# Forward pass of a four-layer graph neural network over 20000 edges

A Trainium2 kernel in raw Bass, and a series of changes to it. Each change is traced through the code, then its result is given.

`rank_edges` turns the edges into one-hot rows, compares and counts them with the tensor engine in PSUM, and lets the vector engine derive each edge's slot; `write_records` scatters the records through a ring of eight with indirect DMAs. `edge_pass` gathers table rows by indirect DMA into a ring of four and sums them into blocks of 128 nodes with one-hot matmuls that alternate between two PSUM slots. `node_stage` takes the ten node blocks through normalisation, transposes, dense matmuls and stores, also with two slots. Every engine has its own instruction stream in a block, often with the first iteration peeled off the loop, and semaphores with running counts order the streams. Between stages, `give_back` clears the semaphores and ends with a barrier of all engines.

## The inputs

The reference program's inputs, by name, type and shape:

~~~text
x: float32 [1250, 512]
src: int32 [20000]
dst: int32 [20000]
edge_type_2: int32 [20000]
edge_type_8: int32 [20000]
edge_weight: float32 [20000]
L0_gnn_W: float32 [512, 1024]
L0_gnn_b: float32 [512]
L1_gnn_W: float32 [512, 512]
L1_gnn_a_src: float32 [8, 64]
L1_gnn_a_dst: float32 [8, 64]
L1_gnn_et_emb: float32 [8, 8]
L1_gnn_ln_gamma: float32 [512]
L1_gnn_ln_beta: float32 [512]
L2_gnn_W_self: float32 [512, 512]
L2_gnn_W_neigh: float32 [512, 512]
L2_gnn_bias: float32 [512]
L2_gnn_gamma: float32 [512]
L2_gnn_beta: float32 [512]
L3_gnn_basis1: float32 [30, 512, 512]
L3_gnn_att1: float32 [2, 30]
L3_gnn_gate_w1: float32 [2, 512, 1]
L3_gnn_root1: float32 [512, 512]
L3_gnn_bias1: float32 [512]
L3_gnn_basis2: float32 [30, 512, 512]
L3_gnn_att2: float32 [2, 30]
L3_gnn_gate_w2: float32 [2, 512, 1]
L3_gnn_root2: float32 [512, 512]
L3_gnn_bias2: float32 [512]
~~~

## The kernel

This version passes the check below. Parts that the changes do not touch are left out, as marked.

~~~python
import concourse.bass as bass
from concourse import mybir
from contextlib import ExitStack
import numpy as np
F32, BF16, I32 = mybir.dt.float32, mybir.dt.bfloat16, mybir.dt.int32
ALU, ACT, AX = mybir.AluOpType, mybir.ActivationFunctionType, mybir.AxisListType
P = 128
N, E, D = 1250, 20000, 512
NB = -(-N // P)
NP = NB * P
EP, T = 125, 160
GT = 16
HI, LO = NP // 32, 32
KO = HI + LO
PAIRS = E // 256 + NB
SLOTS = 2 * PAIRS
ROWS = SLOTS * P
RC = 8
LOC, COL1, COL2, COL3, COL4, ROW = 0, 1, 2, 3, 4, 7
H, DH = 8, 64
def stage_semaphores(nc, ctx, name):
    taken = []
    def give_back():
        nc.clear_and_free_semaphores(taken)
        nc.all_engine_barrier(sem_only=True)
    ctx.callback(give_back)
    def sem(what):
        taken.append(nc.alloc_semaphore(name=f"{name}_{what}_{nc.next_id()}"))
        return taken[-1]
    return sem
def chain(eng, sem):
    count = [0]
    def link(ins):
        count[0] += 1
        ins.then_inc(sem, 1)
        eng.wait_ge(sem, count[0])
    return link
def constants():
    m = np.arange(HI)
    c = {}
    c["ident"] = np.eye(P)
    e = np.arange(P)
    c["earlier"] = (e[None, :] < e[:, None]) * 1.0
    c["iota_hi"] = np.tile(np.arange(HI), (P, 1))
    c["iota_lo"] = np.tile(np.arange(LO), (P, 1))
    c["iota_p"] = np.tile(np.arange(P), (P, 1))
    c["pair_start"] = np.tile(np.arange(PAIRS) * 256, (P, 1))
    def rows40(a):
        out = np.zeros((P, a.shape[1]))
        out[:HI] = a
        return out
    c["same_block"] = rows40((m[:, None] // 4 == m[None, :] // 4) * 1.0)
    c["lower_in_block"] = rows40(((m[:, None] // 4 == m[None, :] // 4) & (m[:, None] < m[None, :])) * 1.0)
# ... lines 54 to 62 left out
CONSTS, CAT = constants()
class Const:
    def __init__(self, tile, tileb):
        self.t, self.b = tile, tileb
    def f(self, name, parts=P):
        a, b = CAT[name]
        return self.t[0:parts, a:b]
def rank_edges(nc, name, C, identb, key, fields, rec, pair_block, row_major):
    with ExitStack() as ctx:
        sb = lambda n, s, d: ctx.enter_context(nc.sbuf_tensor(f"{name}_{n}", s, d))
# ... lines 73 to 90 left out
        with ExitStack() as c1:
            sem = stage_semaphores(nc, c1, name)
            pt = c1.enter_context(nc.psum_tensor(f"{name}_pT", [KO, 2, 8, 128], BF16))
            pc = c1.enter_context(nc.psum_tensor(f"{name}_pC", [HI, GT, LO], F32))
            pe_ = c1.enter_context(nc.psum_tensor(f"{name}_pE", [EP, 4, 4, 128], F32))
# ... lines 96 to 101 left out
            def _(v):
# ... lines 103 to 108 left out
                for f, iota, a, n in ((hif, "iota_hi", 0, HI), (lof, "iota_lo", HI, LO)):
                    nc.vector.tensor_tensor(
                        onehot[:, :, a:a + n],
                        C.f(iota, EP).unsqueeze(1).to_broadcast([EP, T, n]),
                        f[:, :].unsqueeze(2).to_broadcast([EP, T, n]), ALU.is_equal,
                    ).then_inc(onehots_ready, 1)
                with v.Fori(0, T // GT) as g:
                    for u in range(GT):
                        if u % 4 == 0:
                            v.wait_ge(compared, g * 4 + (u // 4 + 1))
                        v.wait_ge(ranked, g * GT + max(u - 3, 0))
                        nc.vector.scalar_tensor_tensor(
                            eqtmp[:, u % 4, :], pe_[:, u // 4, u % 4, 0:EP], 2.0,
                            C.f("earlier", EP)[:, 0:EP], ALU.is_equal, ALU.mult,
                            accum_out=rankin[:, bass.ds(g * GT + u, 1)]).then_inc(ranked, 1)
            @block.tensor
            def _(pe):
                pe.wait_ge(onehots_ready, 2)
                with pe.Fori(0, T // GT) as g:
                    pe.wait_ge(moved, g * 3)
                    for u in range(GT):
                        ins = nc.tensor.transpose(
                            pt[:, u // 8, u % 8, 0:EP],
                            onehot[:, bass.ds(g * GT + u, 1), :].rearrange("p a n -> p (a n)"),
                            identb[0:EP, 0:EP])
                        if u % 8 == 7:
                            ins.then_inc(transposed, 1)
                    for u in range(GT):
                        oh = onehot[:, bass.ds(g * GT + u, 1), :].rearrange("p a n -> p (a n)")
                        ins = nc.tensor.matmul(pc[:, u, :], oh[:, 0:HI], oh[:, HI:KO],
                                               start=True, stop=True)
                    ins.then_inc(counted, 1)
                    pe.wait_ge(moved, g * 3 + 2)
                    pe.wait_ge(ranked, g * GT)
                    for u in range(GT):
                        oh = onehotT[:, bass.ds(g * GT + u, 1), :].rearrange("p a n -> p (a n)")
                        ins = nc.tensor.matmul(pe_[:, u // 4, u % 4, 0:EP], oh, oh, start=True, stop=True)
                        if u % 4 == 3:
                            ins.then_inc(compared, 1)
            @block.scalar
            def _(act):
                with act.Fori(0, T // GT) as g:
                    for w in range(2):
                        act.wait_ge(transposed, g * 2 + (w + 1))
                        nc.scalar.copy(
                            onehotT[:, bass.ds(g * GT + w * 8, 8), :], pt[:, w, :, 0:EP]).then_inc(moved, 1)
                    act.wait_ge(counted, g + 1)
                    nc.scalar.copy(cnt[:, :, bass.ds(g * GT, GT)].rearrange("p l t -> p t l"),
                                   pc[:, :, :]).then_inc(moved, 1)
        with ExitStack() as c1:
            sem = stage_semaphores(nc, c1, name)
            ps = c1.enter_context(nc.psum_tensor(f"{name}_pS", [HI, 4], F32))
            pp = c1.enter_context(nc.psum_tensor(f"{name}_pP", [1, PAIRS], F32))
            pg = c1.enter_context(nc.psum_tensor(f"{name}_pG", [EP, 2, GT, LO], F32))
# ... lines 163 to 168 left out
            def _(v):
# ... lines 170 to 172 left out
                nc.vector.tensor_tensor_scan(flat(inc), flat(cnt),
                                             small[:, 1:2].to_broadcast([HI, LO * T]), 0.0,
                                             ALU.add, ALU.add).then_inc(tot_ready, 1)
                v.wait_ge(summed, 1)
                link(nc.vector.tensor_scalar(smalli[:, 0:1], ps[:, 0:1], 255.0, None, ALU.add))
# ... lines 178 to 192 left out
                with v.Fori(0, T // GT // 2) as g:
                    for w in range(2):
                        v.wait_ge(gathered, g * 2 + (w + 1))
                        nc.vector.tensor_tensor(tmp[:, :, :], pg[:, w, :, :],
                                                onehot[:, bass.ds(g * 2 * GT + w * GT, GT), HI:KO],
                                                ALU.mult).then_inc(taken, 1)
                        v.wait_ge(taken, g * 2 + (w + 1))
                        nc.vector.tensor_reduce(rankto[:, bass.ds(g * 2 * GT + w * GT, GT)], tmp[:, :, :],
                                                AX.X, ALU.add).then_inc(s_red, 1)
                        v.wait_ge(s_red, g * 2 + (w + 1))
                link(nc.vector.tensor_tensor(ki[:, :], rankto[:, :], rankin[:, :], ALU.add))
# ... lines 204 to 215 left out
                for col, f in fields:
                    link(nc.vector.tensor_copy(rec[:, :, col], f))
            @block.tensor
            def _(pe):
                pe.wait_ge(tot_ready, 1)
                total = inc[:, LO - 1, T - 1:T]
                nc.tensor.matmul(ps[:, 0:1], C.f("same_block", HI), total, start=True, stop=True
                                 ).then_inc(summed, 1)
                pe.wait_ge(pads_ready, 1)
                nc.tensor.matmul(ps[:, 1:2], C.f("lower_in_block", HI), total, start=True, stop=True)
                nc.tensor.matmul(ps[:, 2:3], C.f("first_of_lower_block", HI), small[:, 2:3],
                                 start=True, stop=True).then_inc(summed, 1)
                pe.wait_ge(pairs_ready, 1)
                nc.tensor.matmul(pp[:, :], C.f("block_head", HI), atleast[:, :], start=True, stop=True
                                 ).then_inc(summed, 1)
                pe.wait_ge(prefix_ready, 1)
                with pe.Fori(0, T // GT // 2) as g:
                    for w in range(2):
                        pe.wait_ge(taken, g * 2 + (w - 1) if w else g * 2)
                        for u in range(GT):
                            t = g * 2 * GT + (w * GT + u)
                            oh = onehotT[0:HI, bass.ds(t, 1), :].rearrange("p a n -> p (a n)")
                            nc.tensor.matmul(pg[:, w, u, :], oh, prea[:, :, bass.ds(t, 1)].rearrange("p l a -> p (l a)"),
                                             start=True, stop=False)
                            ins = nc.tensor.matmul(pg[:, w, u, :], oh, preb[:, :, bass.ds(t, 1)].rearrange("p l a -> p (l a)"),
                                                   start=False, stop=True)
                        ins.then_inc(gathered, 1)
def write_records(nc, name, rec, table, fill):
    RING = 8
    with ExitStack() as ctx:
        sem = stage_semaphores(nc, ctx, name)
        ring = ctx.enter_context(nc.sbuf_tensor(f"{name}_rec_ring", [EP, RING, RC], F32))
        filled, copied = sem("table_filled"), sem("rec_copied")
        checked = sem("checked")
        written = [sem(f"rec_written{k}") for k in range(RING)]
        block = ctx.enter_context(nc.Block())
        @block.sync
        def _(sp):
            sp.dma_start(table.rearrange("(p s) c -> p (s c)", p=P),
                         fill[:, :].rearrange("p (s c) -> p s c", c=RC).rearrange("p s c -> p (s c)")).then_inc(filled, 16)
            sp.wait_ge(filled, 16)
        @block.gpsimd
        def _(pool):
            pool.wait_ge(filled, 16)
            with pool.Fori(0, T // RING) as i:
                for k in range(RING):
                    pool.wait_ge(written[k], i * 16)
                    nc.gpsimd.tensor_copy(ring[:, k, :],
                                          rec[:, bass.ds(i * RING + k, 1), :].rearrange("p a c -> p (a c)")
                                          ).then_inc(copied, 1)
                    pool.wait_ge(copied, i * RING + (k + 1))
                    pool.sem_inc(checked, 1)
                    pool.indirect_dma_start(table, bass.IndirectOffsetOnAxis(ring[:, k, ROW:ROW + 1].bitcast(I32), 0),
                                            ring[:, k, :], None).then_inc(written[k], 16)
            for k in range(RING):
                pool.wait_ge(written[k], T // RING * 16)
def wait(eng, sem, value):
    if isinstance(value, int) and value <= 0:
        return
    eng.wait_ge(sem, value)
def peeled(eng, n, body):
    body(0)
    with eng.Fori(1, n) as i:
        body(i)
def flat(ap):
    return ap.rearrange("p a n -> p (a n)")
RINGP = 4
BODYP = 8
NSTEP = PAIRS // BODYP
def edge_pass(nc, name, C, tables, idx, loc, pair_block, acc, kind, weight=None, side=None):
    nt = len(tables)
    ns = {"weighted": H, "counted": 1}.get(kind, 0)
    with ExitStack() as ctx:
        sb = lambda n, s, d: ctx.enter_context(nc.sbuf_tensor(f"{name}_{n}", s, d))
# ... lines 290 to 293 left out
        ps = ctx.enter_context(nc.psum_tensor(f"{name}_ps", [P, 2, D], F32))
        psn = ctx.enter_context(nc.psum_tensor(f"{name}_psn", [P, 2, D], F32)) if ns else None
# ... lines 296 to 301 left out
        @block.gpsimd
        def _(pool):
            def step(i):
                for half in range(2):
                    for q in range(RINGP):
                        wait(pool, got[q], (i * 2 + (half - 1)) * (32 * nt))
                    for t in range(nt):
                        ins = nc.gpsimd.tensor_copy(idxr[:, t, half, :],
                                                    idx[t][:, bass.ds(i * 16 + half * 8, 8)])
                    ins.then_inc(idx_copied, 1)
                    pool.wait_ge(idx_copied, i * 2 + (half + 1))
                    for q in range(RINGP):
                        wait(pool, summed, i * BODYP + (half * 4 + q - 3))
                        pool.sem_inc(sent, 1)
                        for s in range(2):
                            for t in range(nt):
                                pool.indirect_dma_start(
                                    rows[:, q, s, t, :], None, tables[t],
                                    bass.IndirectOffsetOnAxis(idxr[:, t, half, q * 2 + s:q * 2 + s + 1], 0),
                                ).then_inc(got[q], 16)
            peeled(pool, NSTEP, step)
        @block.vector
        def _(v):
            link_sem = zeroed
            nc.vector.memset(acc[:, :, :], 0.0).then_inc(zeroed, 1)
            if ns:
                nc.vector.memset(side[:, :, :], 0.0).then_inc(zeroed, 1)
            if kind == "counted":
                nc.vector.memset(ones[:, :], 1.0).then_inc(zeroed, 1)
            v.wait_ge(zeroed, 1 + (ns > 0) + (kind == "counted"))
            def accumulate(i, m):
                j1 = i * BODYP + (m + 1)
                b = v.value_load(pair_block[0:1, bass.ds(i * BODYP + m, 1)], min_val=0, max_val=NB - 1)
                v.wait_ge(summed, j1)
                wait(v, added, i * BODYP + m)
                a = flat(acc[:, bass.ds(b, 1), :])
                nc.vector.tensor_tensor(a, ps[:, m % 2, :], a, ALU.add).then_inc(added, 1)
                if ns:
                    wait(v, nadded, i * BODYP + m)
                    a = flat(side[:, bass.ds(b, 1), :])
                    nc.vector.tensor_tensor(a, psn[:, m % 2, 0:ns], a, ALU.add).then_inc(nadded, 1)
            def step(i):
                for m in range(BODYP):
                    wait(v, summed, i * BODYP + (m - 1))
                    nc.vector.tensor_tensor(
                        ohr[:, m % 2, :, :],
# ... lines 348 to 351 left out
                    if kind == "relu_sum":
                        v.wait_ge(got[q], (i * 2 + (m // 4 + 1)) * (32 * nt))
                        nc.vector.tensor_tensor(rows[:, q, :, 0, :], rows[:, q, :, 0, :],
                                                rows[:, q, :, 1, :], ALU.add).then_inc(msg_ready, 1)
                    if kind == "weighted":
                        v.wait_ge(got[q], (i * 2 + (m // 4 + 1)) * (32 * nt))
# ... lines 358 to 367 left out
        if kind == "relu_sum":
            @block.scalar
            def _(act):
                def step(i):
                    for m in range(BODYP):
                        act.wait_ge(msg_ready, i * BODYP + (m + 1))
                        r = rows[:, m % RINGP, :, 0, :]
                        nc.scalar.activation(r, r, ACT.Relu).then_inc(relu_done, 1)
                peeled(act, NSTEP, step)
        @block.tensor
        def _(pe):
            pe.wait_ge(zeroed, 1 + (ns > 0) + (kind == "counted"))
            def step(i):
                for m in range(BODYP):
                    j1 = i * BODYP + (m + 1)
# ... lines 383 to 388 left out
                    else:
                        pe.wait_ge(got[q], (i * 2 + (m // 4 + 1)) * (32 * nt))
                    wait(pe, added, i * BODYP + (m - 1))
                    if ns:
                        wait(pe, nadded, i * BODYP + (m - 1))
                    for s in range(2):
                        ins = nc.tensor.matmul(ps[:, m % 2, :], ohr[:, m % 2, s, :], rows[:, q, s, 0, :],
# ... lines 396 to 403 left out
def layer_stats(link, nc, v, act_sem, dve_sem, src, S, n):
    for b in range(NB):
        link(nc.vector.bn_stats(S["bn"][:, b, :], src[:, b, :]))
        link(nc.vector.bn_aggr(S["mv"][:, b, :], S["bn"][:, b, :]))
    nc.vector.tensor_scalar(S["var"][:, :], S["mv"][:, :, 1], 1e-5, None, ALU.add).then_inc(dve_sem, 1)
    v.wait_ge(act_sem, n)
    link(nc.vector.reciprocal(S["rstd"][:, :], S["sd"][:, :]))
def node_stage(nc, name, C, X, acc, S, pre, n_stats, weights, norm_src, save, gate=None):
    nw = len(weights)
    with ExitStack() as ctx:
        sb = lambda n, s, d: ctx.enter_context(nc.sbuf_tensor(f"{name}_{n}", s, d))
        sem = stage_semaphores(nc, ctx, name)
        xn = sb("x_block", [P, 2, D], F32)
        xt = sb("xT_block", [P, 2, 4, P], F32)
        yr = sb("y_ring", [P, 2, nw, D], F32)
        tmp = sb("tmp", [P, D], F32)
        gates = sb("gates", [P, 2, 2], F32)
        pt = ctx.enter_context(nc.psum_tensor(f"{name}_pT", [P, 4, P], F32))
        py = ctx.enter_context(nc.psum_tensor(f"{name}_pY", [P, 2, nw, D], F32))
        pgate = ctx.enter_context(nc.psum_tensor(f"{name}_pGate", [P, 2, 2], F32)) if gate is not None else None
        s_dve, s_var, s_sd, pre_done = sem("dve_chain"), sem("var_ready"), sem("sd_ready"), sem("pre_done")
        normed, saved, transposed, xcopied = sem("normed"), sem("saved"), sem("transposed"), sem("xcopied")
        multiplied, dve_out, act_out, s_tmp = sem("multiplied"), sem("dve_out"), sem("act_out"), sem("s_tmp")
        gated = sem("gated")
        stored = [sem(f"stored{k}") for k in range(2)]
        on_dve = [w for w, (_, kind, _) in enumerate(weights) if kind in ("bias_table", "bias_keep")]
        on_act = [w for w, (_, kind, _) in enumerate(weights) if kind in ("table", "gated", "attend")]
        tabled = [w for w, (_, kind, _) in enumerate(weights) if kind != "bias_keep"]
        attend = [w for w, (_, kind, _) in enumerate(weights) if kind == "attend"]
        n_dve = len(on_dve) + len(attend)
        block = ctx.enter_context(nc.Block())
        @block.vector
        def _(v):
            link = chain(v, s_dve)
            if pre:
                pre(link, v, s_var, s_sd)
            def norm(b, k):
                wait(v, transposed, b - 1)
                wait(v, saved, b - 1)
                if norm_src is not None:
                    nc.vector.tensor_scalar(xn[:, k, :], flat(norm_src[:, bass.ds(b, 1), :]),
                                            S["mv"][:, bass.ds(b, 1), 0], S["rstd"][:, bass.ds(b, 1)],
                                            ALU.subtract, ALU.mult).then_inc(normed, 1)
                else:
                    nc.vector.tensor_copy(xn[:, k, :], flat(X[:, bass.ds(b, 1), :])).then_inc(normed, 1)
                v.wait_ge(normed, b + 1)
                if save:
                    nc.vector.tensor_copy(flat(X[:, bass.ds(b, 1), :]), xn[:, k, :]).then_inc(saved, 1)
                else:
                    v.sem_inc(saved, 1)
            def finish(b, k, rounds):
                v.wait_ge(multiplied, b + 1)
                if set(on_dve) & set(tabled):
                    wait(v, stored[k], rounds * (16 * len(tabled)))
                for w in on_dve:
                    _, kind, (bias, keep) = weights[w]
                    o = yr[:, k, w, :] if kind == "bias_table" else flat(keep[:, bass.ds(b, 1), :])
                    ins = nc.vector.tensor_tensor(o, py[:, k, w, :], bias, ALU.add)
                if on_dve:
                    ins.then_inc(dve_out, 1)
                for w in attend:
                    v.wait_ge(act_out, b + 1)
                    for n, (vec, est) in enumerate(weights[w][2]):
                        wait(v, s_tmp, b * 4 + 2 * n)
                        nc.vector.tensor_tensor(tmp[:, :], yr[:, k, w, :], vec, ALU.mult).then_inc(s_tmp, 1)
                        v.wait_ge(s_tmp, b * 4 + (2 * n + 1))
                        nc.vector.tensor_reduce(flat(est[:, bass.ds(b, 1), :]),
                                                tmp[:, :].rearrange("p (h d) -> p h d", h=H),
                                                AX.X, ALU.add).then_inc(s_tmp, 1)
                    v.wait_ge(s_tmp, b * 4 + 4)
                    v.sem_inc(dve_out, 1)
            def step(i):
                for k in range(2):
                    norm(i * 2 + k, k)
                    if k or not isinstance(i, int):
                        finish(i * 2 + (k - 1), 1 - k, i if k else i - 1)
            peeled(v, NB // 2, step)
            finish(NB - 1, 1, NB // 2 - 1)
        @block.tensor
        def _(pe):
            def turn(b, k):
                pe.wait_ge(normed, b + 1)
                wait(pe, xcopied, b)
                for c in range(4):
                    ins = nc.tensor.transpose(pt[:, c, :], xn[:, k, c * P:(c + 1) * P], C.f("ident"))
                ins.then_inc(transposed, 1)
            def multiply(b, k):
                pe.wait_ge(xcopied, b + 1)
                if n_dve:
                    wait(pe, dve_out, b - 1)
                wait(pe, act_out, b - 1)
                for w in range(nw):
                    for c in range(4):
                        ins = nc.tensor.matmul(py[:, k, w, :], xt[:, k, c, :], weights[w][0][:, c, :],
                                               start=c == 0, stop=c == 3)
                if gate is not None:
                    wait(pe, gated, b)
                    for c in range(4):
                        ins = nc.tensor.matmul(pgate[:, k, :], xt[:, k, c, :], gate[:, c, :],
                                               start=c == 0, stop=c == 3)
                ins.then_inc(multiplied, 1)
            def step(i):
                for k in range(2):
                    turn(i * 2 + k, k)
                    if k or not isinstance(i, int):
                        multiply(i * 2 + (k - 1), 1 - k)
            peeled(pe, NB // 2, step)
            multiply(NB - 1, 1)
        @block.scalar
        def _(act):
# ... lines 514 to 516 left out
            def copy_x(b, k):
                act.wait_ge(transposed, b + 1)
                wait(act, multiplied, b - 1)
                nc.scalar.copy(xt[:, k, :, :], pt[:, :, :]).then_inc(xcopied, 1)
            def finish(b, k, rounds):
                act.wait_ge(multiplied, b + 1)
                if gate is not None:
                    nc.scalar.activation(gates[:, k, :], pgate[:, k, :], ACT.Sigmoid).then_inc(gated, 1)
                    act.wait_ge(gated, b + 1)
                if on_act:
                    wait(act, stored[k], rounds * (16 * len(tabled)))
                for w in on_act:
                    _, kind, extra = weights[w]
                    scale = gates[:, k, extra:extra + 1] if kind == "gated" else 1.0
                    ins = nc.scalar.activation(yr[:, k, w, :], py[:, k, w, :], ACT.Copy, scale=scale)
                ins.then_inc(act_out, 1)
            def step(i):
                for k in range(2):
                    copy_x(i * 2 + k, k)
                    if k or not isinstance(i, int):
                        finish(i * 2 + (k - 1), 1 - k, i if k else i - 1)
            peeled(act, NB // 2, step)
            finish(NB - 1, 1, NB // 2 - 1)
        @block.sync
        def _(sp):
            with sp.Fori(0, NB // 2) as i:
                for k in range(2):
                    b = i * 2 + k
                    rows = sp.snap(b * P)
                    if n_dve:
                        sp.wait_ge(dve_out, b + 1)
                    sp.wait_ge(act_out, b + 1)
                    for w in tabled:
                        sp.dma_start(S["targets"][w][bass.ds(rows, P), :], yr[:, k, w, :]).then_inc(stored[k], 16)
            for k in range(2):
                sp.wait_ge(stored[k], NB // 2 * 16 * len(tabled))
def transpose_weights(nc, name, C, pairs):
    n = len(pairs)
    with ExitStack() as ctx:
        sem = stage_semaphores(nc, ctx, name)
        raw = ctx.enter_context(nc.sbuf_tensor(f"{name}_raw", [P, 2, 4, D], F32))
        pt = ctx.enter_context(nc.psum_tensor(f"{name}_pT", [P, 2, 4, P], F32))
# ... lines 559 to 562 left out
        def _(sp):
            for m, (w, _) in enumerate(pairs):
                wait(sp, turned, (m - 1) * 4)
                sp.dma_start(raw[:, m % 2, :, :], w.rearrange("(c p) i -> p c i", p=P)).then_inc(loaded[m % 2], 16)
            for k in range(min(n, 2)):
                sp.wait_ge(loaded[k], (n + 1 - k) // 2 * 16)
        @block.tensor
        def _(pe):
            for m in range(n):
                pe.wait_ge(loaded[m % 2], (m // 2 + 1) * 16)
                for ic in range(4):
                    g = m * 4 + ic
                    wait(pe, copied, g - 1)
                    for oc in range(4):
                        ins = nc.tensor.transpose(pt[:, g % 2, oc, :], raw[:, m % 2, oc, ic * P:(ic + 1) * P],
                                                  C.f("ident"))
                    ins.then_inc(turned, 1)
        @block.scalar
        def _(act):
            for m, (_, out) in enumerate(pairs):
                for ic in range(4):
                    g = m * 4 + ic
                    act.wait_ge(turned, g + 1)
                    nc.scalar.copy(out[:, ic, :], pt[:, g % 2, :, :].rearrange("p o n -> p (o n)")).then_inc(copied, 1)
BASES, REL = 30, 2
BCH = 4
BW = 4096
BN = D * D // BCH // BW
def contract_basis(nc, name, basis, att, wtab):
    K = BCH * BASES
    with ExitStack() as ctx:
        sb = lambda n, s, d: ctx.enter_context(nc.sbuf_tensor(f"{name}_{n}", s, d))
# ... lines 595 to 598 left out
        ps = ctx.enter_context(nc.psum_tensor(f"{name}_ps", [P, 4, D], F32))
# ... lines 600 to 607 left out
        def _(sp):
            sp.wait_ge(zeroed, 1)
            with nc.allow_non_contiguous_dma("60 attention weights, once"):
                for c in range(BCH):
                    for r in range(REL):
                        sp.dma_start(mix[c * BASES:(c + 1) * BASES, r * BCH + c:r * BCH + c + 1],
                                     att[r:r + 1, :].rearrange("r b -> b r")).then_inc(mixed, 16)
            def step(i):
                for k in range(2):
                    wait(sp, used, (i * 2 + (k - 1)) * 2)
                    for c in range(BCH):
                        sp.dma_start(piece[c * BASES:(c + 1) * BASES, k, :],
                                     src[c, :, bass.ds((i * 2 + k) * BW, BW)]).then_inc(loaded[k], 16)
            peeled(sp, BN // 2, step)
        @block.vector
        def _(v):
            nc.vector.memset(mix[:, :], 0.0).then_inc(zeroed, 1)
        @block.tensor
        def _(pe):
            pe.wait_ge(mixed, 16 * BCH * REL)
            def step(i):
                for k in range(2):
                    pe.wait_ge(loaded[k], (i + 1) * (16 * BCH))
                    for s in range(2):
                        n = i * 4 + (k * 2 + s)
                        wait(pe, moved, n - 3)
                        for q in range(4):
                            f = (s * 4 + q) * D
                            ins = nc.tensor.matmul(ps[32 * q:32 * q + 32, k * 2 + s, :], mix[:, :],
                                                   piece[:, k, f:f + D], start=True, stop=True,
                                                   skip_group_check=True)
                        ins.then_inc(used, 1)
            peeled(pe, BN // 2, step)
        @block.scalar
        def _(act):
            def step(i):
                for k in range(2):
                    wait(act, stored[k], i * 64)
                    for s in range(2):
                        act.wait_ge(used, i * 4 + (k * 2 + s + 1))
                        nc.scalar.copy(wout[:, k, s, :], ps[:, k * 2 + s, :]).then_inc(moved, 1)
                    act.wait_ge(moved, i * 4 + (k * 2 + 2))
                    for q in range(4):
                        act.dma_start(
                            dst[:, bass.ds((i * 2 + k) * BW, BW)].rearrange("r (s f) -> r s f", s=2)[:, :, q * D:(q + 1) * D],
                            wout[32 * q:32 * q + REL * BCH, k, :, :]).then_inc(stored[k], 16)
            peeled(act, BN // 2, step)
            for k in range(2):
                act.wait_ge(stored[k], BN // 2 * 64)
def attention_weights(nc, name, C, table, es_t, ed_t, emb, exd):
    with ExitStack() as ctx:
        sb = lambda n, s, d: ctx.enter_context(nc.sbuf_tensor(f"{name}_{n}", s, d))
# ... lines 660 to 675 left out
        pr = ctx.enter_context(nc.psum_tensor(f"{name}_pr", [H, 4, P], F32))
        pc = ctx.enter_context(nc.psum_tensor(f"{name}_pc", [P, 2, H], F32))
# ... lines 678 to 687 left out
        def _(sp):
            sp.dma_start(flat(recs[:, :, :]), table.rearrange("(p s) c -> p (s c)", p=P)).then_inc(loaded, 16)
            sp.dma_start(flat(embv[:, :, :]), emb.rearrange("t h -> (t h)").partition_broadcast(P)).then_inc(loaded, 16)
            sp.wait_ge(set_before, 1)
            sp.dma_start(before[1:P, :], table.rearrange("(p s) c -> p s c", p=P)[0:P - 1, SLOTS - 1, :]
                         ).then_inc(loaded, 16)
            sp.wait_ge(loaded, 48)
            sp.wait_ge(exd_ready, 1)
            sp.dma_start(exd.rearrange("(p s) h -> p (s h)", p=P), flat(es[:, :, :])).then_inc(s_out, 16)
            sp.wait_ge(s_out, 16)
        @block.gpsimd
        def _(pool):
            pool.wait_ge(idx_ready, 1)
            def step(i):
                for half in range(2):
                    wait(pool, landed[half], i * (16 * 16))
                    nc.gpsimd.tensor_copy(idxr[:, half, :, :], idx[:, :, bass.ds(i * 16 + half * 8, 8)]
                                          ).then_inc(idx_copied, 1)
                    wait(pool, out_copied, i * 4 + (half * 2))
                    pool.wait_ge(idx_copied, i * 2 + (half + 1))
                    pool.sem_inc(sent, 1)
                    for s in range(8):
                        for t, tab in enumerate((es_t, ed_t)):
                            pool.indirect_dma_start(
                                gr[:, half, t, s, :], None, tab,
                                bass.IndirectOffsetOnAxis(idxr[:, half, t, s:s + 1], 0)).then_inc(landed[half], 16)
            peeled(pool, SLOTS // 16, step)
        @block.scalar
        def _(act):
            def step(i):
                for half in range(2):
                    act.wait_ge(landed[half], (i + 1) * 256)
                    for t, o in enumerate((es, ed)):
                        nc.scalar.copy(o[:, bass.ds(i * 16 + half * 8, 8), :], gr[:, half, t, :, :]).then_inc(out_copied, 1)
            peeled(act, SLOTS // 16, step)
            act.wait_ge(exp_in, 1)
            nc.scalar.activation(es[:, :, :].rearrange("p s h -> p h s"), e[:, :, :], ACT.Exp).then_inc(exd_ready, 1)
# ... lines 725 to 789 left out
        def _(pe):
            pe.wait_ge(cols_ready, 1)
            for n in range(4):
                ins = nc.tensor.transpose(pr[:, n, :], cols[:, n, :], C.f("ident"))
            ins.then_inc(turned, 1)
            pe.wait_ge(cols_ready, 2)
            for n in range(2):
                ins = nc.tensor.transpose(pc[:, n, :], carry[:, n, :], C.f("ident", H)[:, 0:H])
            ins.then_inc(turned, 1)
def gnn(nc, ins, consts, out):
    dram = lambda n, s: nc.dram_tensor(n, s, F32, kind="Internal").ap()
# ... lines 801 to 804 left out
    VECS = ["L0_gnn_b", "L1_gnn_ln_gamma", "L1_gnn_ln_beta", "L2_gnn_bias", "L2_gnn_gamma", "L2_gnn_beta",
            "L3_gnn_bias1", "L3_gnn_bias2", "L1_gnn_a_src", "L1_gnn_a_dst"]
    with ExitStack() as top:
        keep = lambda n, s, d: top.enter_context(nc.sbuf_tensor(n, s, d))
        C = Const(keep("const_table", [P, CONSTS.shape[1]], F32), None)
# ... lines 810 to 813 left out
        with ExitStack() as ctx:
            sb = lambda n, s, d: ctx.enter_context(nc.sbuf_tensor(n, s, d))
# ... lines 816 to 825 left out
                def _(sp):
                    for n, k in enumerate(("src", "dst", "edge_type_2", "edge_type_8")):
                        sp.dma_start(raw[:, n, :], ins[k].rearrange("(p t) -> p t", t=T)).then_inc(edges_in, 16)
                    sp.dma_start(fld[:, WT, :], ins["edge_weight"].rearrange("(p t) -> p t", t=T)).then_inc(edges_in, 16)
                    sp.dma_start(C.t[:, :], consts).then_inc(const_in, 16)
                    sp.wait_ge(edges_in, 80)
                    sp.wait_ge(const_in, 16)
                @block.vector
                def _(v):
                    link = chain(v, s_dve)
                    link(nc.vector.memset(fill[:, :], 0.0))
                    link(nc.vector.memset(fill[:, :].rearrange("p (s c) -> p s c", c=RC)[:, :, LOC], -1.0))
                    for k in rec:
                        link(nc.vector.memset(rec[k][:, :, :], 0.0))
                    v.wait_ge(edges_in, 80)
                    link(nc.vector.tensor_copy(fld[:, 0:4, :], raw[:, :, :]))
                    link(nc.vector.tensor_scalar(fld[:, RELROW, :], fld[:, T2, :], 0.0, float(NP),
                                                 ALU.not_equal, ALU.mult))
                    link(nc.vector.tensor_tensor(fld[:, RELROW, :], fld[:, RELROW, :], fld[:, DST, :], ALU.add))
                    v.wait_ge(const_in, 16)
                    link(nc.vector.tensor_copy(identb[:, :], C.f("ident")))
# ... lines 847 to 855 left out
        V = {n: vec[:, k, :] for k, n in enumerate(VECS)}
        W = [keep(f"weights{n}", [P, 4, D], F32) for n in range(3)]
        gate_w = keep("gate_w", [P, 2, 4, REL], F32)
        S = {"bn": keep("bn", [P, NB, 6], F32), "mv": keep("mv", [P, NB, 2], F32), "var": keep("var", [P, NB], F32),
# ... lines 860 to 864 left out
        with ExitStack() as ctx:
            sem = stage_semaphores(nc, ctx, "load")
            recs = ctx.enter_context(nc.sbuf_tensor("recs_in", [P, 2, SLOTS, RC], F32))
# ... lines 868 to 870 left out
            def _(sp):
                sp.dma_start(flat(recs[:, 0, :, :]), tab["src"].rearrange("(p s) c -> p (s c)", p=P)).then_inc(recs_in, 16)
                with nc.allow_non_contiguous_dma("records of 32 bytes"):
                    sp.dma_start(recs[:, 1, :, :], tab["dst"].rearrange("(s p) c -> p s c", p=P)).then_inc(recs_in, 16)
                for k, n in enumerate(VECS):
                    a = ins[n]
                    if len(a.shape) == 2:
                        a = a.rearrange("a b -> (a b)")
                    sp.dma_start(vec[:, k, :], a.partition_broadcast(P)).then_inc(vecs_in, 16)
                with nc.allow_non_contiguous_dma("gate weights, once"):
                    for l in range(2):
                        for r in range(REL):
                            sp.dma_start(gate_w[:, l, :, r],
                                         ins[f"L3_gnn_gate_w{l + 1}"][r, :, :].rearrange("(c p) a -> p (c a)", p=P)
                                         ).then_inc(vecs_in, 16)
                full = N // P
                sp.dma_start(X[:, 0:full, :], ins["x"][0:full * P, :].rearrange("(b p) d -> p b d", p=P)).then_inc(x_in, 16)
                sp.wait_ge(x_zero, 1)
                sp.dma_start(X[0:N - full * P, full, :], ins["x"][full * P:N, :]).then_inc(x_in, 16)
                sp.wait_ge(x_in, 32)
                sp.wait_ge(vecs_in, 16 * (len(VECS) + 4))
            @block.vector
            def _(v):
                link = chain(v, s_dve)
                nc.vector.memset(X[:, NB - 1, :], 0.0).then_inc(x_zero, 1)
                v.wait_ge(recs_in, 32)
                for m, k in enumerate(("src", "dst")):
                    link(nc.vector.tensor_copy(loc[k][:, :], recs[:, m, :, LOC]))
                for k, m, col in (("p", 0, COL1), ("q", 0, COL2), ("rel", 0, COL3), ("h", 1, COL1)):
                    link(nc.vector.tensor_copy(idx[k][:, :], recs[:, m, :, col]))
# ... lines 901 to 917 left out
            def _(sp):
                with nc.allow_non_contiguous_dma("scores of 32 bytes"):
                    sp.dma_start(tab["es"].rearrange("(b p) h -> p b h", p=P), est[:, :, :]).then_inc(s_e, 16)
                    sp.dma_start(tab["ed"].rearrange("(b p) h -> p b h", p=P), edt[:, :, :]).then_inc(s_e, 16)
                sp.wait_ge(s_e, 32)
# ... lines 923 to 927 left out
            def _(sp):
                with nc.allow_non_contiguous_dma("edge weights of 32 bytes"):
                    sp.dma_start(wt[:, :, :], tab["ex"].rearrange("(s p) h -> p s h", p=P)).then_inc(s_w, 16)
                sp.wait_ge(s_w, 16)
# ... lines 932 to 973 left out
                def _(sp):
                    for r in range(REL):
                        sp.dma_start(W[r][:, :, :], wt_dram[r * BCH:(r + 1) * BCH, :].rearrange(
                            "c (p o) -> p c o", o=D)).then_inc(s_w, 16)
                    sp.dma_start(W[2][:, :, :], ins[f"L3_gnn_root{l + 1}"].rearrange("(c p) o -> p c o", p=P)
                                 ).then_inc(s_w, 16)
                    sp.wait_ge(s_w, 48)
# ... lines 981 to 990 left out
            def _(v):
                link = chain(v, s_dve)
                link(nc.vector.tensor_tensor(acc[:, :, :], acc[:, :, :], held[:, :, :], ALU.add))
                link(nc.vector.tensor_tensor(acc[:, :, :], acc[:, :, :], X[:, :, :], ALU.add))
                layer_stats(link, nc, v, s_sd, s_var, acc, S, 1)
                for b in range(NB):
                    nc.vector.tensor_scalar(acc[:, b, :], acc[:, b, :], S["mv"][:, b, 0:1], S["rstd"][:, b:b + 1],
                                            ALU.subtract, ALU.mult).then_inc(final, 1)
            @block.scalar
            def _(act):
                act.wait_ge(s_var, 1)
                nc.scalar.activation(S["sd"][:, :], S["var"][:, :], ACT.Sqrt).then_inc(s_sd, 1)
            @block.sync
            def _(sp):
                full = N // P
                sp.wait_ge(final, NB)
                sp.dma_start(out[0:full * P, :].rearrange("(b p) d -> p b d", p=P), acc[:, 0:full, :]).then_inc(s_out, 16)
                sp.dma_start(out[full * P:N, :], acc[0:N - full * P, full, :]).then_inc(s_out, 16)
                sp.wait_ge(s_out, 32)
_INS = ["x", "src", "dst", "edge_type_2", "edge_type_8", "edge_weight", "L0_gnn_W", "L0_gnn_b", "L1_gnn_W",
# ... lines 1011 to 1014 left out
def kernel(**inputs):
# ... lines 1016 to 1021 left out
    consts = nc.dram_tensor("constants", CONSTS.shape, _mybir.dt.float32, kind="ExternalInput").ap()
    for name in _INS:
        a = _np.ascontiguousarray(inputs[name])
        arrays[f"in_{name}"] = a
        aps[name] = nc.dram_tensor(f"in_{name}", a.shape, _mybir.dt.from_np(a.dtype), kind="ExternalInput").ap()
    out = nc.dram_tensor("out", (N, D), _mybir.dt.float32, kind="ExternalOutput").ap()
# ... lines 1028 to 1031 left out
~~~

## The check

Each version is built for the chip and then run in the instruction-level simulator with its race detector on. The run must end, and the outputs must be finite and agree with the reference within bounds. A version can fail by a data race (a PSUM bank conflict among them), a semaphore race, a deadlock, NaN or inf, wrong values, a read of memory that it has not written, or a refusal by the build. The simulator fills memory that was never written with NaN and refuses most reads of bytes that still belong to an earlier tile.

## Change 1, to the kernel above

This one passes the check and is taken as given; a later change starts from it.

~~~diff
--- before.py
+++ after.py
@@ -430,7 +430,7 @@
         on_act = [w for w, (_, kind, _) in enumerate(weights) if kind in ("table", "gated", "attend")]
         tabled = [w for w, (_, kind, _) in enumerate(weights) if kind != "bias_keep"]
         attend = [w for w, (_, kind, _) in enumerate(weights) if kind == "attend"]
-        n_dve = len(on_dve) + len(attend)
+        n_dve, n_act = len(on_dve) + len(attend), len(on_act)
         block = ctx.enter_context(nc.Block())
         @block.vector
         def _(v):
@@ -458,11 +458,9 @@
                 for w in on_dve:
                     _, kind, (bias, keep) = weights[w]
                     o = yr[:, k, w, :] if kind == "bias_table" else flat(keep[:, bass.ds(b, 1), :])
-                    ins = nc.vector.tensor_tensor(o, py[:, k, w, :], bias, ALU.add)
-                if on_dve:
-                    ins.then_inc(dve_out, 1)
+                    nc.vector.tensor_tensor(o, py[:, k, w, :], bias, ALU.add).then_inc(dve_out, 1)
                 for w in attend:
-                    v.wait_ge(act_out, b + 1)
+                    v.wait_ge(act_out, (b + 1) * n_act)
                     for n, (vec, est) in enumerate(weights[w][2]):
                         wait(v, s_tmp, b * 4 + 2 * n)
                         nc.vector.tensor_tensor(tmp[:, :], yr[:, k, w, :], vec, ALU.mult).then_inc(s_tmp, 1)
~~~

## Change 2, on top of change 1

~~~diff
--- before.py
+++ after.py
@@ -488,8 +488,8 @@
             def multiply(b, k):
                 pe.wait_ge(xcopied, b + 1)
                 if n_dve:
-                    wait(pe, dve_out, b - 1)
-                wait(pe, act_out, b - 1)
+                    wait(pe, dve_out, (b - 1) * n_dve)
+                wait(pe, act_out, (b - 1) * n_act)
                 for w in range(nw):
                     for c in range(4):
                         ins = nc.tensor.matmul(py[:, k, w, :], xt[:, k, c, :], weights[w][0][:, c, :],
@@ -526,8 +526,7 @@
                 for w in on_act:
                     _, kind, extra = weights[w]
                     scale = gates[:, k, extra:extra + 1] if kind == "gated" else 1.0
-                    ins = nc.scalar.activation(yr[:, k, w, :], py[:, k, w, :], ACT.Copy, scale=scale)
-                ins.then_inc(act_out, 1)
+                    nc.scalar.activation(yr[:, k, w, :], py[:, k, w, :], ACT.Copy, scale=scale).then_inc(act_out, 1)
             def step(i):
                 for k in range(2):
                     copy_x(i * 2 + k, k)
@@ -542,8 +541,9 @@
                     b = i * 2 + k
                     rows = sp.snap(b * P)
                     if n_dve:
-                        sp.wait_ge(dve_out, b + 1)
-                    sp.wait_ge(act_out, b + 1)
+                        sp.wait_ge(dve_out, (b + 1) * n_dve)
+                    if n_act:
+                        sp.wait_ge(act_out, (b + 1) * n_act)
                     for w in tabled:
                         sp.dma_start(S["targets"][w][bass.ds(rows, P), :], yr[:, k, w, :]).then_inc(stored[k], 16)
             for k in range(2):
~~~

The change raises `act_out` once per activation and scales the `dve_out` and `act_out` waits in `multiply` and on the sync engine by `n_dve` and `n_act`. Two things are to be checked: whether each block raises the two semaphores by exactly `n_dve` and `n_act` in every stage, and whether the scaled waits in `multiply` cover all reads of the `py` slot it overwrites.

In the version it starts from, VectorE's `finish` raises `dve_out` once per `on_dve` add, and `v.sem_inc(dve_out, 1)` adds one per attend weight, so a block gives `len(on_dve) + len(attend)`, the definition of `n_dve`. On ScalarE the loop `for w in on_act:` now raises `act_out` at each activation, `n_act` times per block; the Sigmoid raises `gated` instead. These counts follow from the lengths of the lists, whatever a stage puts in them. Ten blocks give 10 × `n_dve` and 10 × `n_act`, the values that the sync engine awaits at b = 9, and the attend wait at `(b + 1) * n_act` now names the end of block b.

`multiply(b, k)` overwrites `py[:, k]`, last used by block b - 2. Its readers are the `on_dve` adds and the `on_act` activations; attend reads `yr`. Each engine raises its counts in block order, so `(b - 1) * n_dve` and `(b - 1) * n_act` stand for blocks 0 to b - 2 finished. At b = 0 the values are not positive and `wait` emits nothing.

Verdict: it passes the check.

Result: the version passed the check.

## Change 3, on top of change 2

~~~diff
--- before.py
+++ after.py
@@ -490,14 +490,13 @@
                 if n_dve:
                     wait(pe, dve_out, (b - 1) * n_dve)
                 wait(pe, act_out, (b - 1) * n_act)
+                if gate is not None:
+                    wait(pe, gated, b - 1)
+                    for c in range(4):
+                        nc.tensor.matmul(pgate[:, k, :], xt[:, k, c, :], gate[:, c, :], start=c == 0, stop=c == 3)
                 for w in range(nw):
                     for c in range(4):
                         ins = nc.tensor.matmul(py[:, k, w, :], xt[:, k, c, :], weights[w][0][:, c, :],
-                                               start=c == 0, stop=c == 3)
-                if gate is not None:
-                    wait(pe, gated, b)
-                    for c in range(4):
-                        ins = nc.tensor.matmul(pgate[:, k, :], xt[:, k, c, :], gate[:, c, :],
                                                start=c == 0, stop=c == 3)
                 ins.then_inc(multiplied, 1)
             def step(i):
~~~

The change issues the `pgate` matmuls before the `py` matmuls in `multiply` and relaxes their `gated` wait from `b` to `b - 1`. Two things are to be checked: whether writing `pgate[:, k, :]` stays clear of the scalar engine's read of the other slot in the same PSUM bank, and whether `multiplied`, raised by the last `py` matmul, also covers the `pgate` results.

`pgate` is `[P, 2, 2]` in fp32, 16 bytes per partition, so both slots lie in one 2 KiB bank. `multiply(0)` raises `multiplied` to 1, and ScalarE's `finish(0)` then reads `pgate[:, 0, :]` with the Sigmoid. The tensor engine goes on to `turn(2)` and `multiply(1)`. `turn(2)` waits for `normed` at 3, a VectorE count that stands behind `act_out` only where there are attend weights, which belong to layer 1 while the gates belong to layer 3, and for `xcopied` at 2. `multiply(1)` waits for `xcopied` at 2, raised by `copy_x(1)`, which ScalarE issues before `finish(0)`; its `dve_out`, `act_out` and `gated` values are all 0. The new order then writes `pgate[:, 1, :]` at once, with nothing placing it after the Sigmoid.

The Trainium skill's page PSUM — Partial Sum Buffer states that two engines on one bank and quadrant collide even at different addresses, reads included. Here both span all 128 partitions, so separate slots do not help.

`multiplied` itself is sound: matmuls complete in program order, so the last `py` matmul also covers the earlier `pgate` ones. The unordered bank access remains.

Verdict: it fails with a data race.

Result: the version failed with a data race.

~~~text
PsumBankConflict: PSUM bank conflict (core 0): PE WRITE(n3_pGate) and the earlier Activation READ(n3_pGate) both use PSUM bank 7, partitions 0-31, and nothing orders them: the earlier instruction is Activation instruction #377 and engine PE is only synchronized with Activation instructions through #376. Two engines may not access one 2048-byte PSUM bank within the same 32-partition quadrant at the same time, reads included and whether or not their bytes overlap (here partitions 0-127 on Activation and 0-127 on PE): the bank is one single-ported RAM per partition and the hardware does not arbitrate. On trn2 the NEFF runs to completion and NRT reports TRAINIUM_NC_ERROR_TYPE_PSUM_COLLISION (NRT_EXEC_COMPLETED_WITH_ERR, code 1004), a colliding read can return corrupted data and a colliding Activation or DVE write is mostly dropped; measured for every pairing of a PE write, an Activation read or write and a DVE read or write in one block, clean across quadrants and across banks. Order the two with a semaphore wait, or put them on different banks. (neuron-cc's scheduler fences such pairs, in a pass concourse does not run; Tile serializes the accesses to each PSUM bank.)
[cut]
~~~

## Change 4, on top of change 2

~~~diff
--- before.py
+++ after.py
@@ -488,8 +488,8 @@
             def multiply(b, k):
                 pe.wait_ge(xcopied, b + 1)
                 if n_dve:
-                    wait(pe, dve_out, (b - 1) * n_dve)
-                wait(pe, act_out, (b - 1) * n_act)
+                    wait(pe, dve_out, b - 1)
+                wait(pe, act_out, b - 1)
                 for w in range(nw):
                     for c in range(4):
                         ins = nc.tensor.matmul(py[:, k, w, :], xt[:, k, c, :], weights[w][0][:, c, :],
@@ -540,10 +540,11 @@
                 for k in range(2):
                     b = i * 2 + k
                     rows = sp.snap(b * P)
+                    on_dve_done, on_act_done = sp.snap((b + 1) * n_dve), sp.snap((b + 1) * n_act)
                     if n_dve:
-                        sp.wait_ge(dve_out, (b + 1) * n_dve)
+                        sp.wait_ge(dve_out, on_dve_done)
                     if n_act:
-                        sp.wait_ge(act_out, (b + 1) * n_act)
+                        sp.wait_ge(act_out, on_act_done)
                     for w in tabled:
                         sp.dma_start(S["targets"][w][bass.ds(rows, P), :], yr[:, k, w, :]).then_inc(stored[k], 16)
             for k in range(2):
~~~

The change returns the `dve_out` and `act_out` waits in `multiply` to `b - 1` and snaps the sync engine's scaled wait values. Two things are to be checked: whether waits at `b - 1`, with semaphores raised once per instruction, order all reads of a `py` slot before its rewrite, and whether `on_dve_done` and `on_act_done` hold the current block's values at each sync wait.

With one increment per instruction, a stage with two `on_act` weights raises `act_out` by 2 per block. At b = 5 the wait `b - 1` asks for 4, reached after blocks 0 and 1, while `py[:, 1]` was last read for block 3. That count alone is too low, but other waits stand before the matmuls. `pe.wait_ge(xcopied, b + 1)` needs `copy_x(b)`, which ScalarE's `step` issues after `finish(b - 2)`. `turn(b)`, ahead of `multiply(b)` on the tensor engine, needs `normed` at b + 1, and VectorE's `step` issues `norm(b)` after `finish(b - 2)`. The Trainium skill's page PSUM — Partial Sum Buffer states that the ScalarE and VectorE queues are strict FIFO, so both engines' reads of the slot have ended.

On the sync engine both snaps stand in the loop body, below `b = i * 2 + k`, once for each `k`. They hold `(b + 1) * n_dve` and `(b + 1) * n_act`, the totals through block b, so each DMA still follows every write of its `yr` slot.

Verdict: it passes the check.

Result: the version passed the check.

## Change 5, on top of change 2

~~~diff
--- before.py
+++ after.py
@@ -526,7 +526,8 @@
                 for w in on_act:
                     _, kind, extra = weights[w]
                     scale = gates[:, k, extra:extra + 1] if kind == "gated" else 1.0
-                    nc.scalar.activation(yr[:, k, w, :], py[:, k, w, :], ACT.Copy, scale=scale).then_inc(act_out, 1)
+                    ins = nc.scalar.activation(yr[:, k, w, :], py[:, k, w, :], ACT.Copy, scale=scale)
+                ins.then_inc(act_out, 1)
             def step(i):
                 for k in range(2):
                     copy_x(i * 2 + k, k)
@@ -540,10 +541,11 @@
                 for k in range(2):
                     b = i * 2 + k
                     rows = sp.snap(b * P)
+                    on_dve_done, on_act_done = sp.snap((b + 1) * n_dve), sp.snap((b + 1) * n_act)
                     if n_dve:
-                        sp.wait_ge(dve_out, (b + 1) * n_dve)
+                        sp.wait_ge(dve_out, on_dve_done)
                     if n_act:
-                        sp.wait_ge(act_out, (b + 1) * n_act)
+                        sp.wait_ge(act_out, on_act_done)
                     for w in tabled:
                         sp.dma_start(S["targets"][w][bass.ds(rows, P), :], yr[:, k, w, :]).then_inc(stored[k], 16)
             for k in range(2):
~~~

The change raises `act_out` once per block, on the last activation of the scalar engine's `finish`, and snaps the sync engine's wait values. Two things are to be checked: whether `act_out` reaches the multiples of `n_act` awaited by attend, `multiply` and the sync engine in every stage, and whether `on_dve_done` and `on_act_done` hold the current block's values.

`n_act` is `len(on_act)`. The relational stage loads one weight per relation into `W[r]`, with `REL = 2`, and each gated weight takes its own column of the two in `gates` through `extra`, so `n_act` is 2 there. `ins.then_inc(act_out, 1)` now fires once per block, while `multiply(b)` waits for `act_out` at 2(b - 1) and the sync engine for 2(b + 1). Blocks 0 and 1 bring the count to 2, which lets `multiply(2)` run and the sync engine store block 0. ScalarE finishes block 2, and the count is 3.

`multiply(3)` asks for 4. The fourth increment belongs to ScalarE's `finish(3)`, which waits for `multiplied` at 4, and `multiplied` reaches 4 only at the end of `multiply(3)`. The circle is closed. VectorE waits for the same `multiplied`, and the sync engine at b = 1 for `act_out` at 4.

The snaps themselves are sound: both are computed in the loop body from the current `b`. From b = 1 on, `on_act_done` names a target that is never reached.

Verdict: it deadlocks.

Result: the version deadlocked.

~~~text
DeadlockException: Deadlock detected!
simulate(): machine quiescent with 41 timeline(s) still parked — deadlock:
  core 0 I-11816: parked on SemWait { wait: SyncWait { sync_type: semaphore, id: 108, ant_name: Some("n3_multiplied_8509"), wait_mode: sem_ge_reg, wait_value: None, wait_reg: Some("DVE_tmp_8654") }, receive_overhead_ns: 11 }
  core 0 I-11821: parked on DeviceAcquire { device: Engine { engine: Activation, component: WAIT_STAGE }, role: OTHER, parts: DeviceParts { mask: 65535, mode: 0 } }
  core 0 I-11825: parked on SemWait { wait: SyncWait { sync_type: semaphore, id: 110, ant_name: Some("n3_act_out_8511"), wait_mode: sem_ge_reg, wait_value: None, wait_reg: Some("SP_tmp_8937") }, receive_overhead_ns: 0 }
[cut]
~~~
